# A change to a kernel

A Trainium2 kernel in raw Bass. Each change is traced through the code before it is run; then its result is given, and at the end why.

## The inputs

From the reference program:

~~~python
kernel_name = 'mk_adj_resnorm_d2_adj_64_b86e5b'
_drawn_inputs = setup_inputs
def setup_inputs(seed: int = 0):
    np.random.seed(seed)
    _w = jnp.asarray
    def _rec_inputs():
        import jax
        import jax.numpy as jnp
        _gk = jax.random.key(seed)
        x = -9.806e-05 + 1 * jax.random.normal(jax.random.fold_in(_gk, 1), (8192, 64), jnp.float32)
        _a = jax.random.bernoulli(jax.random.fold_in(_gk, 2), 0.00195312, (8192, 8192))
        adj = _a.astype(jnp.int32)
        return x, adj
    x, adj = _rec_inputs()
    def _L0_gnn_setup():
        import jax, jax.numpy as jnp
        import numpy as np
        ALPHA = 0.2
        NEG_BIG = -9000000000000000.0
        key = jax.random.key(seed)
        k1, k2, k3, k4, k5 = jax.random.split(key, 5)
        N, M, F_in, F_out = (8192, 8192, 64, 64)
        item_embs = jax.random.normal(k1, (N, F_in), dtype=jnp.float32)
        entity_embs = jax.random.normal(k2, (M, F_in), dtype=jnp.float32)
        adj = jax.random.randint(k3, (N, M), 0, 2, dtype=jnp.int32)
        W = jax.random.normal(k4, (F_in, F_out), dtype=jnp.float32)
        a = jax.random.normal(k5, (2 * F_out, 1), dtype=jnp.float32)
        return {'item_embs': item_embs, 'entity_embs': entity_embs, 'adj': adj, 'W': W, 'a': a}
    _L0_gnn_all = _L0_gnn_setup()
    _L0_gnn_in = {k: v for k, v in _L0_gnn_all.items() if k in ('entity_embs', 'W', 'a', )}
    del _L0_gnn_all
    def _L1_gnn_setup():
        import jax, jax.numpy as jnp
        import numpy as np
        N = 20000
        F = 64
        O = 64
        key = jax.random.key(seed)
        k1, k2, k3 = jax.random.split(key, 3)
        x = jax.random.normal(k1, (N, F), dtype=jnp.float32)
        adj = jax.random.randint(k2, (N, N), 0, 2, dtype=jnp.int32)
        stdv = float(np.sqrt(6.0 / (2 * F + O)))
        weight = jax.random.uniform(k3, (2 * F, O), dtype=jnp.float32, minval=-stdv, maxval=stdv)
        bias = jnp.zeros((O,), dtype=jnp.float32)
        return {'x': x, 'adj': adj, 'weight': weight, 'bias': bias}
    _L1_gnn_all = _L1_gnn_setup()
    _L1_gnn_in = {k: v for k, v in _L1_gnn_all.items() if k in ('weight', 'bias', )}
    del _L1_gnn_all
    return {
        "x": x,
        "adj": adj,
        "L0_gnn_entity_embs": _L0_gnn_in["entity_embs"],
        "L0_gnn_W": _L0_gnn_in["W"],
        "L0_gnn_a": _L0_gnn_in["a"],
        "L1_gnn_weight": _L1_gnn_in["weight"],
        "L1_gnn_bias": _L1_gnn_in["bias"],
    }
def setup_inputs(seed=0):
    import zlib
    import numpy as np
    out = dict(_drawn_inputs(seed))
    spreads = {'L1_gnn_bias': (0.0, 0.1)}
    factors = {}
    for name, (base, spread) in spreads.items():
        noise = np.random.default_rng([zlib.crc32(name.encode()), seed]).standard_normal(out[name].shape)
        drawn = base * np.exp(spread * noise) if base else spread * noise
        out[name] = jnp.asarray(drawn.astype(out[name].dtype))
    for name, factor in factors.items():
        out[name] = (out[name] * factor).astype(out[name].dtype)
    return out
~~~

## The kernel

This version passes the check below. Parts that the changes do not touch are left out, as marked.

~~~python
from contextlib import ExitStack
import concourse.bass as bass
from concourse import mybir
F32 = mybir.dt.float32
BF16 = mybir.dt.bfloat16
F16 = mybir.dt.float16
I16 = mybir.dt.int16
I32 = mybir.dt.int32
FP8 = mybir.dt.float8e4
ALU = mybir.AluOpType
ACT = mybir.ActivationFunctionType
AX = mybir.AxisListType
RMAX = bass.bass_isa.ReduceOp.max
P = 128
N = 8192
F = 64
TILES = N // P
IB = 1024
BLOCKS = N // IB
IT = IB // P
PAIR = 2
PAIRS = 4
OCT = PAIR * PAIRS
UNIT = 32
OPU = UNIT // OCT
OPB = TILES // OCT
OCTS = BLOCKS * OPB
RING = 6
PW = PAIR * IB
FE = F + 1
XW = 2 * F + 2
XU = 2 * F + 1
BIG = float(2 ** 17)
SLOPE = 0.2
REST = 1.0 - SLOPE
CODES = 32760.0
LO = 2048.0
EPS = 1e-5
FREE = 2
HALF = 512
def gnn_program(nc, x_t, adj_t, ent_t, w_t, a_col, wt1, bias1, out):
    s_row = nc.dram_tensor("s_row", (TILES, P), F32, kind="Internal").ap()
    edges = nc.dram_tensor("edges", (OCTS * PAIRS, P, PW // 2), I16, kind="Internal").ap()
    x16_d = nc.dram_tensor("x16_d", (BLOCKS, P, IT * XW), F16, kind="Internal").ap()
    x1_d = nc.dram_tensor("x1_d", (BLOCKS, P, IT * F), F32, kind="Internal").ap()
    ctx = ExitStack()
    with ctx:
        def sb(name, shape, dt):
            return ctx.enter_context(nc.sbuf_tensor(name, shape, dt))
        def sem(name):
            return ctx.enter_context(nc.semaphore(name))
        off = sb("off", [P, RING * OCT * IB], BF16)
# ... lines 53 to 56 left out
        prob = sb("prob", [P, 2, IB], F32)
        ent = sb("ent", [P, TILES, FE], F32)
        s_bc = sb("s_bc", [P, 2 * IB], F32)
        rows = sb("rows", [3, 2, IB], BF16)
# ... lines 61 to 63 left out
        t_hi = sb("t_hi", [P, TILES], F32)
        ident = sb("ident", [P, P], F32)
        ident16 = sb("ident16", [P, P], BF16)
        negbig = sb("negbig", [P, P], BF16)
        onesr = sb("onesr", [3, P], BF16)
# ... lines 69 to 73 left out
        mom = sb("mom", [P, 8, IT], F32)
# ... lines 75 to 79 left out
        maxes = sb("maxes", [P, 2, IT], F32)
        decay = sb("decay", [P, IT], F32)
        acc0 = sb("acc0", [P, IT, FE], F32)
        acc1 = sb("acc1", [P, IT, FE], F32)
        xblk = sb("xblk", [P, IT, F], F32)
        ya = sb("ya", [P, IT, F], F32)
        yb = sb("yb", [P, IT, F], F32)
# ... lines 87 to 93 left out
        e_all = off[:, 2 * TILES * F:4 * TILES * F].bitcast(F32).rearrange("p (t f) -> p t f", f=F)
        tmp = off[:, 4 * TILES * F:6 * TILES * F].bitcast(F32).rearrange("p (t f) -> p t f", f=F)
        EW = OCT * IB
        edge2 = off[:, 0:OPB * EW // 2].bitcast(FP8).rearrange("p (v n) -> p v n", v=OPB)
        x16_all = adjb[:, 0:3, :].rearrange("p a b -> p (a b)")[:, 0:TILES * XW // 2].bitcast(F16)\
            .rearrange("p (b t w) -> p b t w", b=BLOCKS, t=IT)
        bestf = cand[:, :].bitcast(F32)
        agg = ent[:, 0:18, :].rearrange("p a b -> p (a b)")[:, 0:9 * XU].rearrange("p (t w) -> p t w", t=9)
        nx = prob[:, 0, :].rearrange("p (t w) -> p t w", t=IT)
        nxT = prob[:, 1, :]
        ps = ctx.enter_context(nc.psum_tensor("ps", [P, 8, HALF], F32))
        score = [ps[:, 2 * n:2 * n + 2, :].rearrange("p a b -> p (a b)") for n in range(2)]
        sums = ps[:, 4:6, 0:4 * FE].rearrange("p a (t w) -> p a t w", t=4)
        sums_flat = ps[:, 4:6, 0:4 * FE]
        turn = ps[:, 6:8, :].rearrange("p a (t w) -> p (a t) w", w=P)
        turn16 = ps[0:3 * IT, 6, 0:HALF].bitcast(BF16)[:, 0:P]
        agg_ps = [ps[:, 3 * n:3 * n + 3, 0:3 * XU] for n in range(2)]
# ... lines 111 to 121 left out
        sbc_ld = sem("sbc_ld")
# ... lines 123 to 129 left out
        oct_done = sem("oct_done")
# ... lines 131 to 133 left out
        epi_a = sem("epi_a")
# ... lines 135 to 140 left out
        rows_ld = sem("rows_ld")
        rows_due = sem("rows_due")
        shift_in = sem("shift_in")
        decay_in = sem("decay_in")
        relu_in = sem("relu_in")
        score_in = sem("score_in")
        prob_in = sem("prob_in")
        sums_free = sem("sums_free")
        xblk_ld = sem("xblk_ld")
        elu_in = sem("elu_in")
        elu_out = sem("elu_out")
        var_in = sem("var_in")
# ... lines 153 to 155 left out
        x1_st = sem("x1_st")
        x1_free = sem("x1_free")
        e2_ld = [sem(f"e2_ld{v}") for v in range(OPB)]
        x2_ld = [sem(f"x2_ld{b}") for b in range(BLOCKS)]
        e2_used = sem("e2_used")
        agg_free = sem("agg_free")
        nx_ld = sem("nx_ld")
        nx_in = sem("nx_in")
        nx_x_in = sem("nx_x_in")
# ... lines 165 to 168 left out
        out_st = sem("out_st")
        block = ctx.enter_context(nc.Block())
        def whole(ap):
            return ap.rearrange("a p n -> (a p) n")
        def over_f(ap):
            return ap.unsqueeze(2).to_broadcast([P, IT, F])
        def over_t(ap):
            return ap.unsqueeze(1).to_broadcast([P, IT, F])
        def pair_of(o, k):
            return off[:, bass.ds((o % RING) * (OCT * IB) + k * PW, PW)]
        def edge_load(sp, b, v):
            sp.dma_start(edge2[:, v, :].bitcast(I16).rearrange("p (k n) -> p k n", k=PAIRS),
                         edges[bass.ds(b * (OPB * PAIRS) + v * PAIRS, PAIRS)]
                         .rearrange("k p n -> p k n")).then_inc(e2_ld[v], 16)
        @block.sync
        def _(sp):
            sp.dma_start(e_all, ent_t.rearrange("p (t f) -> p t f", f=F)).then_inc(ld_in, 16)
            sp.dma_start(w_s[:], w_t).then_inc(ld_in, 16)
            sp.dma_start(a_s[:], a_col).then_inc(ld_in, 16)
# ... lines 188 to 201 left out
            for k in range(PAIRS):
                sp.wait_ge(pair_done, (OCTS - 1) * PAIRS + k + 1)
                sp.dma_start(edges[(OCTS - 1) * PAIRS + k], edge[:, k, :].bitcast(I16)).then_inc(edge_st[k], 16)
            for b in range(BLOCKS):
                if b == BLOCKS - 1:
                    sp.wait_ge(oct_done, OCTS)
                    for k in range(PAIRS):
                        sp.wait_ge(edge_st[k], 16 * OCTS)
                    for v in range(OPB):
                        edge_load(sp, 0, v)
                sp.wait_ge(x16_st, 16 * (b + 1))
                sp.dma_start(x16_all[:, b], x16_d[b].rearrange("p (t w) -> p t w", t=IT)).then_inc(x2_ld[b], 16)
            with sp.Fori(1, BLOCKS) as b:
                for v in range(OPB):
                    sp.wait_ge(e2_used, (b - 1) * OPB + (v + 1))
                    edge_load(sp, b, v)
        @block.gpsimd
        def _(pool):
# ... lines 220 to 258 left out
            def block_of(b, more):
                load_rows(b, 0)
                if more:
                    pool.wait_ge(sbc_ld, b * 16 + 16)
                    pool.wait_ge(oct_done, b * OPB)
                    load_s(b + 1)
                load_rows(b, 1)
                finish_x1(b - 1)
                load_x(b)
            with pool.Fori(1, BLOCKS - 1) as b:
                block_of(b, True)
            block_of(BLOCKS - 1, False)
            finish_x1(BLOCKS - 1)
            pool.wait_ge(x1_st, 16 * BLOCKS)
            for b in range(BLOCKS):
                pool.wait_ge(var_in, BLOCKS + b + 1)
                pool.tensor_tensor(mom[:, 7, :], mom[:, 6, :], half[:, :], ALU.pow).then_inc(var_out, 1)
        @block.vector
        def _(dve):
            V = nc.vector
            at = [0]
            def link(ins, sem_, base=0):
                at[0] += 1
                ins.then_inc(sem_, 1)
                dve.wait_ge(sem_, base + at[0])
            V.memset(a_bc[:].rearrange("p a b -> p (a b)"), 1.0).then_inc(prep, 1)
            V.memset(onesr[:], 1.0).then_inc(prep, 1)
            V.memset(ones[:], 1.0).then_inc(prep, 1)
            V.memset(ent[:, :, F:FE], 1.0).then_inc(prep, 1)
            V.memset(x16[:, :, 2 * F:2 * F + 1], 1.0).then_inc(prep, 1)
            V.memset(x16[:, :, 2 * F + 1:XW], 0.0).then_inc(prep, 1)
            V.memset(sums_flat, 0.0).then_inc(sums_free, 1)
            at[0] = 6
            dve.wait_ge(pool_c, 3)
            V.tensor_scalar(negbig[:], ident[:], -BIG, None, ALU.mult).then_inc(prep, 1)
            V.tensor_copy(ident16[:], ident[:]).then_inc(prep, 1)
            at[0] = 8
            dve.wait_ge(prep, 8)
# ... lines 297 to 302 left out
            def over_tiles(ap):
                return ap.unsqueeze(1).to_broadcast([P, TILES, F])
# ... lines 305 to 323 left out
            link(V.tensor_scalar(t_hi[:], t_lo[:], REST, None, ALU.mult), prep)
            V.tensor_scalar(t_lo[:], t_lo[:], SLOPE, None, ALU.mult).then_inc(const_in, 1)
            dve.wait_ge(pe_prep, 3)
            link(V.tensor_scalar(mean_e[:], ps[:, 6, 2 * F:3 * F], 1.0 / N, None, ALU.mult), prep)
            def sweep_a(o, c, oo, ring_free=True, first=False):
                if ring_free:
                    dve.wait_ge(oct_done, o - (RING - 1))
                for k in range(PAIRS):
                    if not first:
                        dve.wait_ge(edge_st[k], o * 16)
                    dve.wait_ge(adj_ld[k], o * 16 + 16)
                    pair = pair_of(o, k)
                    V.tensor_scalar(pair, adjb[:, k, :], 0.0, None, ALU.is_le).then_inc(off_in, 1)
                    V.tensor_scalar(edge[:, k, :], adjb[:, k, :], 1.0, None, ALU.is_equal,
                                    saturate=False).then_inc(pair_done, 1)
                    dve.wait_ge(off_in, o * PAIRS + (k + 1))
                    if not first or k:
                        dve.wait_ge(best_up, o * PAIRS + k)
                    for n in range(PAIR):
                        tile_off = off[:, bass.ds((o % RING) * (OCT * IB) + (k * PAIR + n) * IB, IB)]
                        jt = (c * OPU + oo) * OCT + (k * PAIR + n)
                        V.tensor_scalar(cand[:, n * IB:(n + 1) * IB], tile_off, 0.0,
                                        code[:, bass.ds(jt, 1)], ALU.is_equal, ALU.mult).then_inc(cand_in, 1)
                    dve.wait_ge(cand_in, o * OCT + (k + 1) * PAIR)
                    V.tensor_tensor(best[:], best[:], cand[:], ALU.max).then_inc(best_up, 1)
            STATS = 8
            def stats(b, c):
                u = 2 * b + c
                at[0] = 0
                def step(ins):
                    link(ins, stat_step, u * STATS)
                dve.wait_ge(best_up, (u + 1) * (OPU * PAIRS))
                V.tensor_tensor(bestf, best[:, 0:IB], best[:, IB:PW], ALU.max).then_inc(best_in, 1)
                dve.wait_ge(best_T, u + 1)
                step(V.tensor_reduce(stat[:, 0, :], turn, AX.X, ALU.max))
                step(V.tensor_scalar(stat[:, 1, :], stat[:, 0, :], small[:, 5:6], small[:, 7:8],
                                     ALU.mult, ALU.add))
                s_b = s_col[:, bass.ds(b * IT, IT)]
                step(V.tensor_tensor(stat[:, 2, :], stat[:, 1, :], s_b, ALU.add))
                step(V.scalar_tensor_tensor(maxes[:, c, :], stat[:, 2, :], SLOPE, stat[:, 2, :],
                                            ALU.mult, ALU.max))
                step(V.scalar_tensor_tensor(stat[:, 3, :], s_b, SLOPE, maxes[:, c, :],
                                            ALU.mult, ALU.subtract))
                step(V.tensor_copy(parts[:, 0, :], stat[:, 3, :]))
                step(V.tensor_tensor(stat[:, 4, :], stat[:, 3, :], parts[:, 0, :], ALU.subtract))
                step(V.tensor_copy(parts[:, 1, :], stat[:, 4, :]))
                V.tensor_tensor(parts[:, 2, :], stat[:, 4, :], parts[:, 1, :], ALU.subtract).then_inc(parts_in, 1)
                if c == 1:
                    V.tensor_tensor(shift[:], maxes[:, 0, :], maxes[:, 1, :], ALU.subtract).then_inc(shift_in, 1)
                dve.wait_ge(parts_T, u + 1)
                if not (isinstance(u, int) and u == 0):
                    dve.wait_ge(rows_ld, u * 16)
                V.tensor_copy(partT[:, :], turn16).then_inc(partT_in, 1)
                assert at[0] == STATS
            def evac0(b):
                dve.wait_ge(oct_done, b * OPB + OPU)
                V.tensor_copy(acc0[:, :, :].rearrange("p (a t) w -> p a t w", a=2), sums).then_inc(epi_a, 1)
                dve.wait_ge(epi_a, b + 1)
                V.memset(sums_flat, 0.0).then_inc(sums_free, 1)
            EPI = 16
            def evac1(b, zero):
                at[0] = 0
                def step(ins):
                    link(ins, epi_step, b * EPI)
                dve.wait_ge(decay_in, b + 1)
                step(V.tensor_tensor(acc0[:, :, :], acc0[:, :, :],
                                     decay[:, :].unsqueeze(2).to_broadcast([P, IT, FE]), ALU.mult))
                dve.wait_ge(oct_done, b * OPB + OPB)
                step(V.tensor_tensor(acc1[:, :, :].rearrange("p (a t) w -> p a t w", a=2), sums,
                                     acc0[:, :, :].rearrange("p (a t) w -> p a t w", a=2), ALU.add))
                if zero:
                    V.memset(sums_flat, 0.0).then_inc(sums_free, 1)
                else:
                    for n in range(2):
                        dve.wait_ge(prob_in, BLOCKS * TILES + FREE)
                        V.memset(agg_ps[n], 0.0).then_inc(agg_free, 1)
                den = acc1[:, :, F:FE].rearrange("p t o -> p (t o)")
                step(V.tensor_scalar(mom[:, 0, :], den, 0.0, None, ALU.is_equal))
                step(V.tensor_tensor(mom[:, 1, :], den, mom[:, 0, :], ALU.add))
                step(V.reciprocal(mom[:, 2, :], mom[:, 1, :]))
                dve.wait_ge(x1_free, b + 1)
                step(V.tensor_tensor(ya[:], acc1[:, :, 0:F], over_f(mom[:, 2, :]), ALU.mult))
                step(V.tensor_tensor(yb[:], over_t(mean_e[:]), over_f(mom[:, 0, :]), ALU.mult))
                step(V.tensor_tensor(ya[:], ya[:], yb[:], ALU.add))
                dve.wait_ge(xblk_ld, b * 16 + 16)
                step(V.tensor_tensor(ya[:], ya[:], xblk[:], ALU.add))
                V.tensor_scalar(yb[:], ya[:], 0.0, None, ALU.min).then_inc(elu_in, 1)
            def norm(step, b):
                step(V.tensor_reduce(mom[:, 3, :], ya[:], AX.X, ALU.add))
# ... lines 413 to 418 left out
            def layer0_end(b):
                at[0] = 9
                def step(ins):
                    link(ins, epi_step, b * EPI)
                dve.wait_ge(elu_out, b + 1)
                step(V.scalar_tensor_tensor(ya[:], ya[:], 0.0, yb[:], ALU.max, ALU.add))
                step(V.scalar_tensor_tensor(ya[:], ya[:], -1.0, xblk[:], ALU.add, ALU.add))
                norm(step, b)
                V.tensor_tensor(ya[:], ya[:], over_f(mom[:, 7, :]), ALU.mult).then_inc(epi_b, 1)
                dve.wait_ge(epi_b, b * 3 + 1)
                V.tensor_copy(x16[:, :, 0:F], ya[:]).then_inc(epi_b, 1)
                dve.wait_ge(epi_b, b * 3 + 2)
                V.tensor_tensor(yb[:], ya[:], x16[:, :, 0:F], ALU.subtract).then_inc(epi_b, 1)
                dve.wait_ge(epi_b, b * 3 + 3)
                V.tensor_scalar(x16[:, :, F:2 * F], yb[:], LO, None, ALU.mult).then_inc(x16_in, 1)
                assert at[0] == EPI
            def clear_best(b):
                V.memset(best[:].bitcast(I32), 0).then_inc(best_clear, 1)
                dve.wait_ge(best_clear, b + 1)
# ... lines 438 to 442 left out
            for oo in range(OPU):
                sweep_a(OPU + oo, 1, oo, OPU + oo >= RING)
            stats(0, 1)
            def block_of(b):
                clear_best(b)
                sweep_a(b * OPB, 0, 0, True)
                evac0(b - 1)
                with dve.Fori(1, OPU) as oo:
                    sweep_a(b * OPB + oo, 0, oo, True)
                stats(b, 0)
                sweep_a(b * OPB + OPU, 1, 0, True)
                evac1(b - 1, True)
                with dve.Fori(1, OPU) as oo:
                    sweep_a(b * OPB + OPU + oo, 1, oo, True)
                stats(b, 1)
                layer0_end(b - 1)
            with dve.Fori(1, BLOCKS) as b:
                block_of(b)
            last = BLOCKS - 1
            evac0(last)
            evac1(last, False)
            layer0_end(last)
            FIN = 10
            def layer1_end(b, n, more):
                at[0] = 0
                def step(ins):
                    link(ins, fin_step, b * FIN)
                dve.wait_ge(e2_used, (b + 1) * OPB)
                step(V.tensor_copy(agg.rearrange("p (a t) w -> p a (t w)", a=3), agg_ps[n]))
                if more:
                    V.memset(agg_ps[n], 0.0).then_inc(agg_free, 1)
                step(V.reciprocal(mom[:, 0, :], agg[:, 0:IT, 2 * F:XU].rearrange("p t o -> p (t o)")))
                if b == 0:
                    dve.wait_ge(x1_st, 16 * BLOCKS)
                else:
                    dve.wait_ge(out_st, b * 16)
                step(V.scalar_tensor_tensor(ya[:], agg[:, 0:IT, F:2 * F], 1.0 / LO, agg[:, 0:IT, 0:F],
                                            ALU.mult, ALU.add))
                V.tensor_tensor(nx[:, :, 0:F], ya[:], over_f(mom[:, 0, :]), ALU.mult).then_inc(nx_in, 1)
                dve.wait_ge(y_ps, b + 1)
                step(V.tensor_tensor(ya[:], ps[:, 6, :].rearrange("p (t f) -> p t f", f=F), xblk[:], ALU.add))
                step(V.tensor_tensor(ya[:], ya[:], over_t(bias_s[:]), ALU.add))
                norm(step, b + BLOCKS)
                V.tensor_tensor(ya[:], ya[:], over_f(mom[:, 7, :]), ALU.mult).then_inc(out_in, 1)
                assert at[0] == FIN
            dve.wait_ge(ld_w, 32)
            for b in range(BLOCKS):
                layer1_end(b, b % 2, b + 2 < BLOCKS)
        @block.scalar
        def _(act):
            A = nc.scalar
            def octet(b, c, oo):
                o = b * OPB + (c * OPU + oo)
                srow = s_bc[:, bass.ds((b % 2) * IB, IB)]
                def relu(t):
                    jt = (c * OPU + oo) * OCT + t
                    act.wait_ge(prob_in, o * OCT + (t + 1))
                    A.activation(score[t % 2], srow, ACT.Relu, scale=REST,
                                 bias=t_hi[:, bass.ds(jt, 1)]).then_inc(relu_in, 1)
                relu(0)
                for t in range(OCT):
                    if t + 1 < OCT:
                        relu(t + 1)
                    jt = (c * OPU + oo) * OCT + t
                    act.wait_ge(score_in, o * OCT + (t + 1))
                    A.activation(prob[:, t % 2, :], score[t % 2], ACT.Exp,
                                 bias=t_lo[:, bass.ds(jt, 1)]).then_inc(prob_in, 1)
            def exp_decay(b):
                act.wait_ge(shift_in, b + 1)
                A.activation(decay[:], shift[:], ACT.Exp).then_inc(decay_in, 1)
            def exp_elu(b):
                act.wait_ge(elu_in, b + 1)
                A.activation(yb[:], yb[:], ACT.Exp).then_inc(elu_out, 1)
            def block_of(b, elu):
                act.wait_ge(sbc_ld, b * 16 + 16)
                with act.Fori(0, OPU // 2) as oo:
                    octet(b, 0, oo)
                if elu:
                    exp_elu(b - 1)
                with act.Fori(OPU // 2, OPU) as oo:
                    octet(b, 0, oo)
                exp_decay(b)
                with act.Fori(0, OPU) as oo:
                    octet(b, 1, oo)
            act.sem_inc(prob_in, FREE)
            act.wait_ge(const_in, 3)
            act.wait_ge(pe_prep, 4)
            block_of(0, False)
            with act.Fori(1, BLOCKS) as b:
                block_of(b, True)
            exp_elu(BLOCKS - 1)
            act.wait_ge(x1_st, 16 * BLOCKS)
            for b in range(BLOCKS):
                if b:
                    act.wait_ge(out_in, b)
                    act.dma_start(out[b - 1], ya[:].rearrange("p t f -> p (t f)")).then_inc(out_st, 16)
                act.dma_start(xblk[:].rearrange("p t f -> p (t f)"), x1_d[b]).then_inc(nx_ld, 16)
                act.wait_ge(nx_ld, 16 * (b + 1))
                A.copy(nx[:, :, F:2 * F], xblk[:]).then_inc(nx_x_in, 1)
                act.wait_ge(nx_T, b + 1)
                A.copy(nxT, turn.rearrange("p t w -> p (t w)")).then_inc(nxT_in, 1)
            act.wait_ge(out_in, BLOCKS)
            act.dma_start(out[BLOCKS - 1], ya[:].rearrange("p t f -> p (t f)")).then_inc(out_st, 16)
            act.wait_ge(out_st, 16 * BLOCKS)
        @block.tensor
        def _(pe):
            M = nc.tensor.matmul
# ... lines 550 to 564 left out
            def turn_best(u):
                pe.wait_ge(best_in, u + 1)
                for t in range(IT):
                    ins = nc.tensor.transpose(turn[:, t, :], bestf[:, t * P:(t + 1) * P], ident[:, :])
                ins.then_inc(best_T, 1)
            def turn_parts(u):
                pe.wait_ge(parts_in, u + 1)
                nc.tensor.transpose(turn16, parts[:, :, :].rearrange("p k t -> p (k t)"),
                                    ident16[:, :]).then_inc(parts_T, 1)
            def octet(b, c, oo, then):
                o = b * OPB + (c * OPU + oo)
                def add(t):
                    if t == 0:
                        pe.wait_ge(rows_ld, (2 * b + c) * 16 + 16)
                    pe.wait_ge(relu_in, o * OCT + (t + 1))
                    for h in range(2):
                        M(score[t % 2][:, h * HALF:(h + 1) * HALF], negbig[:, :],
                          off[:, bass.ds((o % RING) * (OCT * IB) + t * IB + h * HALF, HALF)],
                          start=False, stop=True, skip_group_check=True)
                    for h in range(2):
                        ins = M(score[t % 2][:, h * HALF:(h + 1) * HALF], onesr[:, :],
                                rows[:, c, h * HALF:(h + 1) * HALF], start=False, stop=True,
                                skip_group_check=True)
                    ins.then_inc(score_in, 1)
                def weigh(t):
                    if t == 0:
                        pe.wait_ge(sums_free, 2 * b + c + 1)
                    pe.wait_ge(prob_in, o * OCT + (t + 1 + FREE))
                    jt = (c * OPU + oo) * OCT + t
                    for n in range(IT):
                        ins = M(sums[:, n // 4, n % 4, :], prob[:, t % 2, n * P:(n + 1) * P],
                                ent[:, bass.ds(jt, 1), :].rearrange("p a w -> p (a w)"),
                                start=False, stop=True, skip_group_check=True)
                    if t == OCT - 1:
                        ins.then_inc(oct_done, 1)
                add(0)
                for t in range(OCT):
                    if t + 1 < OCT:
                        add(t + 1)
                    weigh(t)
                    if t in then:
                        then[t]()
            def unit(b, c, more):
                u = 2 * b + c
                with pe.Fori(0, OPU - 1) as oo:
                    octet(b, c, oo, {})
                octet(b, c, OPU - 1, {1: lambda: turn_best(u + 1), 4: lambda: turn_parts(u + 1)} if more else {})
            turn_best(0)
            turn_parts(0)
            with pe.Fori(0, BLOCKS - 1) as b:
                unit(b, 0, True)
                unit(b, 1, True)
            unit(BLOCKS - 1, 0, True)
            unit(BLOCKS - 1, 1, False)
            def edges_of(b, n, then):
                pe.wait_ge(agg_free, b + 1)
                for v in range(OPB):
                    pe.wait_ge(e2_ld[v], b * 16 + 16)
                    pe.wait_ge(x2_ld[v], 16)
                    for t in range(OCT):
                        for m in range(IT):
                            ins = M(agg_ps[n][:, m // 3, (m % 3) * XU:(m % 3 + 1) * XU],
                                    edge2[:, v, t * IB + m * P:t * IB + (m + 1) * P],
                                    x16_all[:, v, t, 0:XU], start=False, stop=True, skip_group_check=True)
                    ins.then_inc(e2_used, 1)
                    if v in then:
                        then[v]()
            def turn_nx(b):
                pe.wait_ge(nx_in, b + 1)
                pe.wait_ge(nx_x_in, b + 1)
                for m in range(IT):
                    ins = nc.tensor.transpose(turn[:, m, :], nx[:, m, :], ident[:, :])
                ins.then_inc(nx_T, 1)
            def apply_weight(b):
                pe.wait_ge(nxT_in, b + 1)
                for m in range(IT):
                    ins = M(ps[:, 6, m * F:(m + 1) * F], nxT[:, m * P:(m + 1) * P], wt_s[:, :],
                            start=True, stop=True)
                ins.then_inc(y_ps, 1)
            edges_of(0, 0, {})
            for b in range(1, BLOCKS):
                edges_of(b, b % 2, {3: lambda: turn_nx(b - 1), 5: lambda: apply_weight(b - 1)})
            turn_nx(BLOCKS - 1)
            apply_weight(BLOCKS - 1)
def kernel(x, adj, L0_gnn_entity_embs, L0_gnn_W, L0_gnn_a, L1_gnn_weight, L1_gnn_bias):
# ... lines 650 to 652 left out
    def tiled(a):
        return np.ascontiguousarray(np.asarray(a).reshape(TILES, P, F).transpose(1, 0, 2)).reshape(P, TILES * F)
# ... lines 655 to 665 left out
    args = [nc.dram_tensor(k, a.shape, mybir.dt.from_np(a.dtype), kind="ExternalInput").ap()
            for k, a in arrays.items()]
    out = nc.dram_tensor("out", (BLOCKS, P, IT * F), F32, kind="ExternalOutput").ap()
# ... lines 669 to 672 left out
~~~

## The check

Each version is built for the chip and then run in the instruction-level simulator with its race detector on. The run must end, and the outputs must be finite and agree with the reference within bounds. A version can fail by a data race, a semaphore race, a deadlock, NaN or inf, wrong values, a read of memory that it has not written, or a refusal by the build. The simulator fills memory that was never written with NaN and refuses most reads of bytes that still belong to an earlier tile.

## Change 1, to the kernel above

~~~diff
--- before.py
+++ after.py
@@ -80,7 +80,7 @@
         maxes = sb("maxes", [P, 2, IT], F32)
         decay = sb("decay", [P, IT], F32)
         acc0 = sb("acc0", [P, IT, FE], F32)
-        acc1 = sb("acc1", [P, IT, FE], F32)
+        accT = sb("accT", [FE, IB], F32)
         xblk = sb("xblk", [P, IT, F], F32)
         ya = sb("ya", [P, IT, F], F32)
         yb = sb("yb", [P, IT, F], F32)
@@ -94,7 +94,9 @@
         e_all = off[:, 2 * TILES * F:4 * TILES * F].bitcast(F32).rearrange("p (t f) -> p t f", f=F)
         tmp = off[:, 4 * TILES * F:6 * TILES * F].bitcast(F32).rearrange("p (t f) -> p t f", f=F)
         EW = OCT * IB
-        edge2 = off[:, 0:OPB * EW // 2].bitcast(FP8).rearrange("p (v n) -> p v n", v=OPB)
+        slot2 = [(OCTS - RING + v // 2) % RING for v in range(OPB)]
+        edge2 = [off[:, slot2[v] * EW + v % 2 * (EW // 2):slot2[v] * EW + (v % 2 + 1) * (EW // 2)].bitcast(FP8)
+                 for v in range(OPB)]
         x16_all = adjb[:, 0:3, :].rearrange("p a b -> p (a b)")[:, 0:TILES * XW // 2].bitcast(F16)\
             .rearrange("p (b t w) -> p b t w", b=BLOCKS, t=IT)
         bestf = cand[:, :].bitcast(F32)
@@ -103,8 +105,7 @@
         nxT = prob[:, 1, :]
         ps = ctx.enter_context(nc.psum_tensor("ps", [P, 8, HALF], F32))
         score = [ps[:, 2 * n:2 * n + 2, :].rearrange("p a b -> p (a b)") for n in range(2)]
-        sums = ps[:, 4:6, 0:4 * FE].rearrange("p a (t w) -> p a t w", t=4)
-        sums_flat = ps[:, 4:6, 0:4 * FE]
+        sums = ps[0:FE, 4:6, :].rearrange("p a b -> p (a b)")
         turn = ps[:, 6:8, :].rearrange("p a (t w) -> p (a t) w", w=P)
         turn16 = ps[0:3 * IT, 6, 0:HALF].bitcast(BF16)[:, 0:P]
         agg_ps = [ps[:, 3 * n:3 * n + 3, 0:3 * XU] for n in range(2)]
@@ -145,7 +146,8 @@
         relu_in = sem("relu_in")
         score_in = sem("score_in")
         prob_in = sem("prob_in")
-        sums_free = sem("sums_free")
+        acc_in = sem("acc_in")
+        acc_T = sem("acc_T")
         xblk_ld = sem("xblk_ld")
         elu_in = sem("elu_in")
         elu_out = sem("elu_out")
@@ -177,7 +179,7 @@
         def pair_of(o, k):
             return off[:, bass.ds((o % RING) * (OCT * IB) + k * PW, PW)]
         def edge_load(sp, b, v):
-            sp.dma_start(edge2[:, v, :].bitcast(I16).rearrange("p (k n) -> p k n", k=PAIRS),
+            sp.dma_start(edge2[v].bitcast(I16).rearrange("p (k n) -> p k n", k=PAIRS),
                          edges[bass.ds(b * (OPB * PAIRS) + v * PAIRS, PAIRS)]
                          .rearrange("k p n -> p k n")).then_inc(e2_ld[v], 16)
         @block.sync
@@ -204,10 +206,10 @@
                 sp.dma_start(edges[(OCTS - 1) * PAIRS + k], edge[:, k, :].bitcast(I16)).then_inc(edge_st[k], 16)
             for b in range(BLOCKS):
                 if b == BLOCKS - 1:
-                    sp.wait_ge(oct_done, OCTS)
                     for k in range(PAIRS):
                         sp.wait_ge(edge_st[k], 16 * OCTS)
                     for v in range(OPB):
+                        sp.wait_ge(oct_done, OCTS - RING + v // 2 + 1)
                         edge_load(sp, 0, v)
                 sp.wait_ge(x16_st, 16 * (b + 1))
                 sp.dma_start(x16_all[:, b], x16_d[b].rearrange("p (t w) -> p t w", t=IT)).then_inc(x2_ld[b], 16)
@@ -270,8 +272,8 @@
             block_of(BLOCKS - 1, False)
             finish_x1(BLOCKS - 1)
             pool.wait_ge(x1_st, 16 * BLOCKS)
-            for b in range(BLOCKS):
-                pool.wait_ge(var_in, BLOCKS + b + 1)
+            with pool.Fori(0, BLOCKS) as b:
+                pool.wait_ge(var_in, b + (BLOCKS + 1))
                 pool.tensor_tensor(mom[:, 7, :], mom[:, 6, :], half[:, :], ALU.pow).then_inc(var_out, 1)
         @block.vector
         def _(dve):
@@ -287,7 +289,6 @@
             V.memset(ent[:, :, F:FE], 1.0).then_inc(prep, 1)
             V.memset(x16[:, :, 2 * F:2 * F + 1], 1.0).then_inc(prep, 1)
             V.memset(x16[:, :, 2 * F + 1:XW], 0.0).then_inc(prep, 1)
-            V.memset(sums_flat, 0.0).then_inc(sums_free, 1)
             at[0] = 6
             dve.wait_ge(pool_c, 3)
             V.tensor_scalar(negbig[:], ident[:], -BIG, None, ALU.mult).then_inc(prep, 1)
@@ -326,9 +327,9 @@
             dve.wait_ge(pe_prep, 3)
             link(V.tensor_scalar(mean_e[:], ps[:, 6, 2 * F:3 * F], 1.0 / N, None, ALU.mult), prep)
             def sweep_a(o, c, oo, ring_free=True, first=False):
-                if ring_free:
-                    dve.wait_ge(oct_done, o - (RING - 1))
                 for k in range(PAIRS):
+                    if ring_free:
+                        dve.wait_ge(score_in, (o - RING) * OCT + (k + 1) * PAIR)
                     if not first:
                         dve.wait_ge(edge_st[k], o * 16)
                     dve.wait_ge(adj_ld[k], o * 16 + 16)
@@ -376,33 +377,25 @@
                 V.tensor_copy(partT[:, :], turn16).then_inc(partT_in, 1)
                 assert at[0] == STATS
             def evac0(b):
-                dve.wait_ge(oct_done, b * OPB + OPU)
-                V.tensor_copy(acc0[:, :, :].rearrange("p (a t) w -> p a t w", a=2), sums).then_inc(epi_a, 1)
+                dve.wait_ge(acc_T, 2 * b + 1)
+                V.tensor_copy(acc0[:, :, :], turn[:, :, 0:FE]).then_inc(epi_a, 1)
                 dve.wait_ge(epi_a, b + 1)
-                V.memset(sums_flat, 0.0).then_inc(sums_free, 1)
             EPI = 16
-            def evac1(b, zero):
+            def evac1(b):
                 at[0] = 0
                 def step(ins):
                     link(ins, epi_step, b * EPI)
                 dve.wait_ge(decay_in, b + 1)
                 step(V.tensor_tensor(acc0[:, :, :], acc0[:, :, :],
                                      decay[:, :].unsqueeze(2).to_broadcast([P, IT, FE]), ALU.mult))
-                dve.wait_ge(oct_done, b * OPB + OPB)
-                step(V.tensor_tensor(acc1[:, :, :].rearrange("p (a t) w -> p a t w", a=2), sums,
-                                     acc0[:, :, :].rearrange("p (a t) w -> p a t w", a=2), ALU.add))
-                if zero:
-                    V.memset(sums_flat, 0.0).then_inc(sums_free, 1)
-                else:
-                    for n in range(2):
-                        dve.wait_ge(prob_in, BLOCKS * TILES + FREE)
-                        V.memset(agg_ps[n], 0.0).then_inc(agg_free, 1)
-                den = acc1[:, :, F:FE].rearrange("p t o -> p (t o)")
+                dve.wait_ge(acc_T, 2 * b + 2)
+                step(V.tensor_tensor(acc0[:, :, :], turn[:, :, 0:FE], acc0[:, :, :], ALU.add))
+                den = acc0[:, :, F:FE].rearrange("p t o -> p (t o)")
                 step(V.tensor_scalar(mom[:, 0, :], den, 0.0, None, ALU.is_equal))
                 step(V.tensor_tensor(mom[:, 1, :], den, mom[:, 0, :], ALU.add))
                 step(V.reciprocal(mom[:, 2, :], mom[:, 1, :]))
                 dve.wait_ge(x1_free, b + 1)
-                step(V.tensor_tensor(ya[:], acc1[:, :, 0:F], over_f(mom[:, 2, :]), ALU.mult))
+                step(V.tensor_tensor(ya[:], acc0[:, :, 0:F], over_f(mom[:, 2, :]), ALU.mult))
                 step(V.tensor_tensor(yb[:], over_t(mean_e[:]), over_f(mom[:, 0, :]), ALU.mult))
                 step(V.tensor_tensor(ya[:], ya[:], yb[:], ALU.add))
                 dve.wait_ge(xblk_ld, b * 16 + 16)
@@ -445,14 +438,16 @@
             stats(0, 1)
             def block_of(b):
                 clear_best(b)
-                sweep_a(b * OPB, 0, 0, True)
+                with dve.Fori(0, 2) as oo:
+                    sweep_a(b * OPB + oo, 0, oo, True)
                 evac0(b - 1)
-                with dve.Fori(1, OPU) as oo:
+                with dve.Fori(2, OPU) as oo:
                     sweep_a(b * OPB + oo, 0, oo, True)
                 stats(b, 0)
-                sweep_a(b * OPB + OPU, 1, 0, True)
-                evac1(b - 1, True)
-                with dve.Fori(1, OPU) as oo:
+                with dve.Fori(0, 2) as oo:
+                    sweep_a(b * OPB + OPU + oo, 1, oo, True)
+                evac1(b - 1)
+                with dve.Fori(2, OPU) as oo:
                     sweep_a(b * OPB + OPU + oo, 1, oo, True)
                 stats(b, 1)
                 layer0_end(b - 1)
@@ -460,19 +455,22 @@
                 block_of(b)
             last = BLOCKS - 1
             evac0(last)
-            evac1(last, False)
+            dve.wait_ge(prob_in, BLOCKS * TILES + FREE)
+            V.memset(agg_ps[0], 0.0).then_inc(agg_free, 1)
+            dve.wait_ge(acc_in, 2 * BLOCKS)
+            V.memset(agg_ps[1], 0.0).then_inc(agg_free, 1)
+            evac1(last)
             layer0_end(last)
             FIN = 10
-            def layer1_end(b, n, more):
+            def layer1_end(b, n, first=False):
                 at[0] = 0
                 def step(ins):
                     link(ins, fin_step, b * FIN)
                 dve.wait_ge(e2_used, (b + 1) * OPB)
                 step(V.tensor_copy(agg.rearrange("p (a t) w -> p a (t w)", a=3), agg_ps[n]))
-                if more:
-                    V.memset(agg_ps[n], 0.0).then_inc(agg_free, 1)
+                V.memset(agg_ps[n], 0.0).then_inc(agg_free, 1)
                 step(V.reciprocal(mom[:, 0, :], agg[:, 0:IT, 2 * F:XU].rearrange("p t o -> p (t o)")))
-                if b == 0:
+                if first:
                     dve.wait_ge(x1_st, 16 * BLOCKS)
                 else:
                     dve.wait_ge(out_st, b * 16)
@@ -486,61 +484,87 @@
                 V.tensor_tensor(ya[:], ya[:], over_f(mom[:, 7, :]), ALU.mult).then_inc(out_in, 1)
                 assert at[0] == FIN
             dve.wait_ge(ld_w, 32)
-            for b in range(BLOCKS):
-                layer1_end(b, b % 2, b + 2 < BLOCKS)
+            layer1_end(0, 0, True)
+            layer1_end(1, 1)
+            with dve.Fori(1, BLOCKS // 2) as two:
+                for n in range(2):
+                    layer1_end(two * 2 + n, n)
         @block.scalar
         def _(act):
             A = nc.scalar
-            def octet(b, c, oo):
-                o = b * OPB + (c * OPU + oo)
-                srow = s_bc[:, bass.ds((b % 2) * IB, IB)]
-                def relu(t):
+            def relu(b, c, oo, t):
+                act.wait_ge(prob_in, (b * OPB + (c * OPU + oo)) * OCT + (t + 1))
+                jt = (c * OPU + oo) * OCT + t
+                A.activation(score[t % 2], s_bc[:, bass.ds((b % 2) * IB, IB)], ACT.Relu, scale=REST,
+                             bias=t_hi[:, bass.ds(jt, 1)]).then_inc(relu_in, 1)
+            def octet(b, c, oo, after, then):
+                for t in range(OCT):
                     jt = (c * OPU + oo) * OCT + t
-                    act.wait_ge(prob_in, o * OCT + (t + 1))
-                    A.activation(score[t % 2], srow, ACT.Relu, scale=REST,
-                                 bias=t_hi[:, bass.ds(jt, 1)]).then_inc(relu_in, 1)
-                relu(0)
-                for t in range(OCT):
-                    if t + 1 < OCT:
-                        relu(t + 1)
-                    jt = (c * OPU + oo) * OCT + t
-                    act.wait_ge(score_in, o * OCT + (t + 1))
+                    act.wait_ge(score_in, (b * OPB + (c * OPU + oo)) * OCT + (t + 1))
                     A.activation(prob[:, t % 2, :], score[t % 2], ACT.Exp,
                                  bias=t_lo[:, bass.ds(jt, 1)]).then_inc(prob_in, 1)
+                    if t in then:
+                        then[t]()
+                    if t + 2 < OCT:
+                        relu(b, c, oo, t + 2)
+                    elif after:
+                        if t + 2 == OCT and after[1] == 0 and c == 1:
+                            act.wait_ge(sbc_ld, after[0] * 16 + 16)
+                        relu(*after, t + 2 - OCT)
+            def evac(u):
+                act.wait_ge(oct_done, u * OPU + OPU)
+                if not (isinstance(u, int) and u == 0):
+                    act.wait_ge(acc_T, u)
+                A.copy(accT[:, :], sums).then_inc(acc_in, 1)
             def exp_decay(b):
                 act.wait_ge(shift_in, b + 1)
                 A.activation(decay[:], shift[:], ACT.Exp).then_inc(decay_in, 1)
             def exp_elu(b):
                 act.wait_ge(elu_in, b + 1)
                 A.activation(yb[:], yb[:], ACT.Exp).then_inc(elu_out, 1)
-            def block_of(b, elu):
-                act.wait_ge(sbc_ld, b * 16 + 16)
-                with act.Fori(0, OPU // 2) as oo:
-                    octet(b, 0, oo)
-                if elu:
-                    exp_elu(b - 1)
-                with act.Fori(OPU // 2, OPU) as oo:
-                    octet(b, 0, oo)
-                exp_decay(b)
-                with act.Fori(0, OPU) as oo:
-                    octet(b, 1, oo)
+            def unit(b, c, after):
+                u = 2 * b + c
+                if isinstance(u, int) and u == 0:
+                    octet(b, c, 0, (b, c, 1), {})
+                else:
+                    octet(b, c, 0, (b, c, 1), {0: lambda: evac(u - 1)})
+                with act.Fori(1, OPU - 1) as oo:
+                    octet(b, c, oo, (b, c, oo + 1), {})
+                if c == 1:
+                    octet(b, c, OPU - 1, after, {0: lambda: exp_decay(b)})
+                elif isinstance(b, int) and b == 0:
+                    octet(b, c, OPU - 1, after, {})
+                else:
+                    octet(b, c, OPU - 1, after, {0: lambda: exp_elu(b - 1)})
             act.sem_inc(prob_in, FREE)
             act.wait_ge(const_in, 3)
             act.wait_ge(pe_prep, 4)
-            block_of(0, False)
-            with act.Fori(1, BLOCKS) as b:
-                block_of(b, True)
-            exp_elu(BLOCKS - 1)
-            act.wait_ge(x1_st, 16 * BLOCKS)
-            for b in range(BLOCKS):
-                if b:
+            act.wait_ge(sbc_ld, 16)
+            last = BLOCKS - 1
+            relu(0, 0, 0, 0)
+            relu(0, 0, 0, 1)
+            unit(0, 0, (0, 1, 0))
+            with act.Fori(0, last) as b:
+                unit(b, 1, (b + 1, 0, 0))
+                unit(b + 1, 0, (b + 1, 1, 0))
+            unit(last, 1, None)
+            evac(2 * last + 1)
+            exp_elu(last)
+            def layer1(b, first=False):
+                if not first:
                     act.wait_ge(out_in, b)
-                    act.dma_start(out[b - 1], ya[:].rearrange("p t f -> p (t f)")).then_inc(out_st, 16)
-                act.dma_start(xblk[:].rearrange("p t f -> p (t f)"), x1_d[b]).then_inc(nx_ld, 16)
-                act.wait_ge(nx_ld, 16 * (b + 1))
+                    act.dma_start(whole(out[bass.ds(b - 1, 1)]), ya[:].rearrange("p t f -> p (t f)"))\
+                        .then_inc(out_st, 16)
+                act.dma_start(xblk[:].rearrange("p t f -> p (t f)"), whole(x1_d[bass.ds(b, 1)]))\
+                    .then_inc(nx_ld, 16)
+                act.wait_ge(nx_ld, b * 16 + 16)
                 A.copy(nx[:, :, F:2 * F], xblk[:]).then_inc(nx_x_in, 1)
                 act.wait_ge(nx_T, b + 1)
                 A.copy(nxT, turn.rearrange("p t w -> p (t w)")).then_inc(nxT_in, 1)
+            act.wait_ge(x1_st, 16 * BLOCKS)
+            layer1(0, True)
+            with act.Fori(1, BLOCKS) as b:
+                layer1(b)
             act.wait_ge(out_in, BLOCKS)
             act.dma_start(out[BLOCKS - 1], ya[:].rearrange("p t f -> p (t f)")).then_inc(out_st, 16)
             act.wait_ge(out_st, 16 * BLOCKS)
@@ -571,51 +595,66 @@
                 pe.wait_ge(parts_in, u + 1)
                 nc.tensor.transpose(turn16, parts[:, :, :].rearrange("p k t -> p (k t)"),
                                     ident16[:, :]).then_inc(parts_T, 1)
-            def octet(b, c, oo, then):
+            def turn_sums(u):
+                pe.wait_ge(acc_in, u + 1)
+                for t in range(IT):
+                    ins = nc.tensor.transpose(turn[:, t, 0:FE], accT[:, t * P:(t + 1) * P], ident[0:FE, 0:FE])
+                ins.then_inc(acc_T, 1)
+            def add(b, c, oo, t):
                 o = b * OPB + (c * OPU + oo)
-                def add(t):
-                    if t == 0:
-                        pe.wait_ge(rows_ld, (2 * b + c) * 16 + 16)
-                    pe.wait_ge(relu_in, o * OCT + (t + 1))
-                    for h in range(2):
-                        M(score[t % 2][:, h * HALF:(h + 1) * HALF], negbig[:, :],
-                          off[:, bass.ds((o % RING) * (OCT * IB) + t * IB + h * HALF, HALF)],
-                          start=False, stop=True, skip_group_check=True)
-                    for h in range(2):
-                        ins = M(score[t % 2][:, h * HALF:(h + 1) * HALF], onesr[:, :],
-                                rows[:, c, h * HALF:(h + 1) * HALF], start=False, stop=True,
-                                skip_group_check=True)
-                    ins.then_inc(score_in, 1)
-                def weigh(t):
-                    if t == 0:
-                        pe.wait_ge(sums_free, 2 * b + c + 1)
+                pe.wait_ge(relu_in, o * OCT + (t + 1))
+                for h in range(2):
+                    M(score[t % 2][:, h * HALF:(h + 1) * HALF], negbig[:, :],
+                      off[:, bass.ds((o % RING) * (OCT * IB) + t * IB + h * HALF, HALF)],
+                      start=False, stop=True, skip_group_check=True)
+                for h in range(2):
+                    ins = M(score[t % 2][:, h * HALF:(h + 1) * HALF], onesr[:, :],
+                            rows[:, c, h * HALF:(h + 1) * HALF], start=False, stop=True,
+                            skip_group_check=True)
+                ins.then_inc(score_in, 1)
+            def octet(b, c, oo, after, then, fresh=False):
+                o = b * OPB + (c * OPU + oo)
+                for t in range(OCT):
+                    if t + 1 < OCT:
+                        add(b, c, oo, t + 1)
+                    elif after:
+                        if oo is last_oo:
+                            pe.wait_ge(rows_ld, (2 * b + c) * 16 + 32)
+                        add(*after, 0)
+                    if fresh and t == 0 and not (isinstance(b, int) and 2 * b + c == 0):
+                        pe.wait_ge(acc_in, 2 * b + c)
                     pe.wait_ge(prob_in, o * OCT + (t + 1 + FREE))
                     jt = (c * OPU + oo) * OCT + t
-                    for n in range(IT):
-                        ins = M(sums[:, n // 4, n % 4, :], prob[:, t % 2, n * P:(n + 1) * P],
-                                ent[:, bass.ds(jt, 1), :].rearrange("p a w -> p (a w)"),
-                                start=False, stop=True, skip_group_check=True)
+                    for h in range(2):
+                        ins = M(sums[:, h * HALF:(h + 1) * HALF],
+                                ent[:, jt, :], prob[:, t % 2, h * HALF:(h + 1) * HALF],
+                                start=fresh and t == 0, stop=True, skip_group_check=True)
                     if t == OCT - 1:
                         ins.then_inc(oct_done, 1)
-                add(0)
-                for t in range(OCT):
-                    if t + 1 < OCT:
-                        add(t + 1)
-                    weigh(t)
                     if t in then:
                         then[t]()
-            def unit(b, c, more):
+            last_oo = OPU - 1
+            def unit(b, c, after):
                 u = 2 * b + c
-                with pe.Fori(0, OPU - 1) as oo:
-                    octet(b, c, oo, {})
-                octet(b, c, OPU - 1, {1: lambda: turn_best(u + 1), 4: lambda: turn_parts(u + 1)} if more else {})
+                first = isinstance(u, int) and u == 0
+                octet(b, c, 0, (b, c, 1), {} if first else {3: lambda: turn_sums(u - 1)}, fresh=True)
+                for oo in range(1, OPU - 1):
+                    octet(b, c, oo, (b, c, oo + 1), {})
+                octet(b, c, last_oo, after, {0: lambda: turn_best(u + 1), 4: lambda: turn_parts(u + 1)} if after else {})
             turn_best(0)
             turn_parts(0)
-            with pe.Fori(0, BLOCKS - 1) as b:
-                unit(b, 0, True)
-                unit(b, 1, True)
-            unit(BLOCKS - 1, 0, True)
-            unit(BLOCKS - 1, 1, False)
+            last = BLOCKS - 1
+            for n in range(12):
+                M(turn[:, 4:8, :].rearrange("p t w -> p (t w)"), negbig[:, :], off[:, 0:HALF],
+                  start=True, stop=True, skip_group_check=True)
+            pe.wait_ge(rows_ld, 16)
+            add(0, 0, 0, 0)
+            unit(0, 0, (0, 1, 0))
+            with pe.Fori(0, last) as b:
+                unit(b, 1, (b + 1, 0, 0))
+                unit(b + 1, 0, (b + 1, 1, 0))
+            unit(last, 1, None)
+            turn_sums(2 * last + 1)
             def edges_of(b, n, then):
                 pe.wait_ge(agg_free, b + 1)
                 for v in range(OPB):
@@ -624,7 +663,7 @@
                     for t in range(OCT):
                         for m in range(IT):
                             ins = M(agg_ps[n][:, m // 3, (m % 3) * XU:(m % 3 + 1) * XU],
-                                    edge2[:, v, t * IB + m * P:t * IB + (m + 1) * P],
+                                    edge2[v][:, t * IB + m * P:t * IB + (m + 1) * P],
                                     x16_all[:, v, t, 0:XU], start=False, stop=True, skip_group_check=True)
                     ins.then_inc(e2_used, 1)
                     if v in then:
@@ -641,9 +680,13 @@
                     ins = M(ps[:, 6, m * F:(m + 1) * F], nxT[:, m * P:(m + 1) * P], wt_s[:, :],
                             start=True, stop=True)
                 ins.then_inc(y_ps, 1)
+            def behind(b):
+                return {3: lambda: turn_nx(b), 5: lambda: apply_weight(b)}
             edges_of(0, 0, {})
-            for b in range(1, BLOCKS):
-                edges_of(b, b % 2, {3: lambda: turn_nx(b - 1), 5: lambda: apply_weight(b - 1)})
+            with pe.Fori(0, BLOCKS // 2 - 1) as two:
+                edges_of(two * 2 + 1, 1, behind(two * 2))
+                edges_of(two * 2 + 2, 0, behind(two * 2 + 1))
+            edges_of(BLOCKS - 1, 1, behind(BLOCKS - 2))
             turn_nx(BLOCKS - 1)
             apply_weight(BLOCKS - 1)
 def kernel(x, adj, L0_gnn_entity_embs, L0_gnn_W, L0_gnn_a, L1_gnn_weight, L1_gnn_bias):
~~~

### Trace

1. The diff, hunk by hunk.
- `acc1` [P,8,65] goes; `accT` [65,1024] F32 arrives.
- `edge2` becomes eight views in `off`, placed by `slot2`.
- `sums` becomes ps[0:65, banks 4-5], 1024 columns.
- `sums_free` goes; `acc_in` and `acc_T` arrive.
- `edge_load` and the sp waits: one `oct_done` wait per v.
- pool: the final `pow` loop becomes a Fori.
- DVE prep: the sums memset goes.
- `sweep_a`: the ring wait moves to `score_in`, per pair.
- `evac0`/`evac1` read `turn` (banks 6-7) on `acc_T`. They run after two sweeps of a unit.
- The agg memsets move before `evac1(last)`; the layer 1 loops are rolled.
- ACT: relu runs two tiles ahead; `evac` copies sums to accT; decay and elu exps move.
- PE: `turn_sums`, swapped weigh operands, cross-octet `add`, 12 warm-up matmuls, rolled edges loop.

2. Edge slots. OCT=8, OPU=4, OPB=8, OCTS=64, RING=6. slot2 is (58+v//2)%6, that is 4,4,5,5,0,0,1,1. Octets 58, 59, 60 and 61 sit in slots 4, 5, 0 and 1, and v=0 waits `oct_done` >= 59, v=7 >= 62. Each half is 4096 bf16 elements, 8192 fp8 bytes, one octet's codes. DVE's own `cand` reads of those octets precede `stats`, hence `rows_ld`, hence the PE octets. No later octet uses these slots (58+6=64). Closed.

3. Ring wait. For o=6, k=0, DVE waits `score_in` >= 2, so PE has read tiles 0 and 1 of octet 0; k=3 waits for 8. For o=63 the wait is 57*8+2 and up. `score_in` is attached to the last matmul of a tile, and by the Trainium skill's TensorE page matmuls complete in program order. The warm-up reads of `off[:, 0:HALF]` come before the first `add`, so `score_in` covers them too. Those reads find octet 0's data, since `turn_best(0)` waits for `best_in`. Closed.

4. Do the warm-up writes hit a live bank? `turn[:, 4:8, :]` is bank 7. DVE's reduce of `turn` precedes `parts_in`, which `turn_parts(0)` waited for. The `turn16` read is in bank 6. Closed.

5. New sums matmul: lhsT `ent[:, jt, :]` [128,65], rhs prob [128,512], output [65,512], one bank each. jt is a Python number because oo is unrolled on PE. `start=fresh and t == 0` holds for h=0 (bank 4) and h=1 (bank 5), once each per unit, so both banks are overwritten at the unit's start, then accumulated. No removed memset is missed. The later agg matmuls accumulate onto zeros whatever the bits are.

6. Evacuation. For u=1, PE's last octet of unit 0 gives `oct_done` 4. ACT, after exp 0 of unit 1, waits `oct_done` >= 4 and copies sums, giving `acc_in` 1. PE waits `acc_in` >= 1 before weigh 0 of unit 1. Can it cycle? PE's `add(*after, 0)` needs, besides the `rows_ld` wait in front of it, only the relu issued at t=6 of the preceding octet, so weigh 7 is reached before `evac` needs it. The accT rewrite in evac(u) waits `acc_T` >= u, so turn_sums(u-1) has read it. The first dynamic evac waits for 0, which holds. Closed.

7. ACT/PE tile pipeline. relu t+2 waits `prob_in` >= o*8+t+3, exactly exp t with FREE=2. exp t+2 overwrites prob[t%2] after `score_in` t+2, whose matmuls follow weigh t on PE; across octets, add 1 of the next follows weigh 7. rows_ld for the next unit is (u+2)*16, right for unit u+1. `sbc_ld` is waited when `after[1] == 0 and c == 1`.

8. Blocking waits. exp_elu(b-1) in unit (b,0) needs evac1(b-1). DVE reaches that after stats(b,0) and octets 8b+4 and 8b+5, which need scores of octets 8b-2 and 8b-1, already made. `acc_T` >= 2b comes from octet 0 of unit 2b. exp_decay(b) needs stats(b,1), which PE serves in the last octet of unit 2b. No cycle appears. `finish_x1`, `load_rows` and `load_x` are left out; no guess is made at them.

9. Who protects `turn` from the next writer? Middle block b=3:
- turn_sums(4) writes in unit 5; evac0(2) reads on `acc_T` >= 5. The next writer is turn_best(6), which waits `best_in` >= 7. DVE gives that in stats(3,0), after evac0(2). Ordered.
- turn_sums(5) follows `rows_ld` of unit 6, thus after the partT copy of `turn16`. evac1(2) reads it; the next writer turn_best(7) waits `best_in` 8, from stats(3,1), after evac1(2). Ordered.
Thus the protection of evac0's read is the `best_in` of the next block's stats.

10. Last block. turn_sums(14) writes `turn[:, t, 0:FE]` in unit 15, octet 0, t=3, and gives `acc_T` 15. DVE's `evac0(last)` waits `acc_T` >= 15 and runs `V.tensor_copy(acc0[:, :, :], turn[:, :, 0:FE])`. Unit 15 is called with `after` None, so there is no turn_best(16). The next writer is `turn_sums(2 * last + 1)`, writing the same columns of banks 6 and 7.
Its wait is `acc_in` >= 16, from ACT evac(15), whose waits are `oct_done` >= 64 and `acc_T` >= 15. Both are PE increments. Does anything on that path include DVE's copy?

11. The path traced back. PE in unit 15 waits relu_in, prob_in and acc_in, all from ACT, and `rows_ld` for unit 15 was met earlier. ACT in unit 15 waits score_in, prob_in, in evac(14) `oct_done` and `acc_T` (both PE increments), and `shift_in` >= 8; the latter is given in stats(7,1), before evac0(7). Its last `elu_in` wait is 7, from evac1(6), also earlier. DVE's copy increments only `epi_a`, which only DVE waits for in the printed code. The removed `sums_free` had tied DVE's evacuation to PE; nothing does so here. The agg_free wait of `edges_of(0, ...)` comes after turn_sums(15).
So the DVE read of `turn` and the PE rewrite are unordered. PE normally has about three octets between them, which makes an overlap in time unlikely, but no semaphore states it.

12. Remaining places. The agg_ps[0] memset waits for `prob_in` 514, the end of all score reads; agg_ps[1] (banks 3-5) also waits `acc_in` 16. Extra memsets in layer1_end(6) and (7) touch banks with no later matmul. accT transposes use [65,128] with `ident[0:FE, 0:FE]`, outputs [128,65]; the operands are legal. accT adds about 2 KiB net. Layer 1's rolled values (2,3 / 4,5 / 6,7 on DVE; edges 1..6 then 7 on PE) match the old ones.

13. Weighing. Arithmetic, bits, ring slots and progress hold up. The one fault is WAR on PSUM banks 6-7 between `evac0(last)` and turn_sums(15), with no happens-before edge on any schedule. A detector that follows semaphores should report it; one that looks only at overlap in time might not. The forecast is a data race.

Verdict before the run: it fails with a data race (chance of passing: 17 in 100).

### Result

The version failed with a data race.

~~~text
PsumBankConflict: PSUM bank conflict (core 0): PE WRITE(ps) and the earlier DVE READ(ps) both use PSUM bank 6, partitions 0-31, and nothing orders them: the earlier instruction is DVE instruction #1665 and engine PE is only synchronized with DVE instructions through #1652.
Prior Instruction I-1833 : DVE TensorCopy wait:S[acc_T]>=15 out=[dt.float32@acc0_set:[[520, 128], [1, 520]]] in=[dt.float32@ps_set+3072:[[4096, 128], [128, 8], [1, 65]]]  update:S[epi_a]++1
Current Instruction I-5236 :  PE Matmult wait:S[acc_in]>=16 out=[dt.float32@ps_set+3072:[[4096, 128], [1, 65]]] in=[dt.float32@ident_set:[[128, 65], [1, 65]], dt.float32@accT_set:[[1024, 65], [1, 128]]] start_tensor_calc=True stop_tensor_calc=True is_transpose=True tile_size=(128, 128) tile_position=(0, 0) 
  Fil
~~~

## Trying a fix

Steps 10 and 11 found this fault: the DVE TensorCopy on acc_T>=15 is evac0(last), and the PE Matmult on acc_in>=16 is turn_sums(15), in bank 6. A repair can make PE wait for the eighth epi_a, the copy's own completion; every earlier rewrite is already ordered.

~~~diff
--- before.py
+++ after.py
@@ -655,4 +655,5 @@
                 unit(b + 1, 0, (b + 1, 1, 0))
             unit(last, 1, None)
+            pe.wait_ge(epi_a, BLOCKS)
             turn_sums(2 * last + 1)
             def edges_of(b, n, then):
~~~

evac0 raises epi_a once per block, so a count of 8 is reached only by the copy of evac0(last). That copy needs acc_T 15, given in octet 0 of unit 15, before the new wait, so no cycle arises. evac1(last) reads turn before nx_in releases turn_nx(0). The remaining risks are a left-out use of epi_a and a second fault in the rolled layer 1 loops or edge slots that this stop hid. Chance of passing: 84 in 100.

The patched version passed the check.

The pass confirms that the missing order between the last `evac0` copy and PE's final transposes was what failed the check, and that the new wait ends the run without deadlock; the patched version was not run on a chip. It cures the fault and keeps change 1 whole. It gives up only the freedom of `turn_sums(15)` to start before that copy completes. The same wait before ACT's copy in `evac(15)` would also order the pair, but earlier than needed.

## Why change 1 failed

The rule is the checker's, and the Trainium skill's PSUM page also requires it: semaphore-guard PSUM by bank × quadrant. Before change 1, `evac0` read banks 4-5, and its memset raised `sums_free`, which PE awaited.

An overlap on a chip would raise PSUM_COLLISION and spoil data, and a late read would take the wrong sums. More than three octets on PE make a hit unlikely.

The trace in hindsight. Steps 10 and 11 decided it, and step 9 rightly found that in a middle block `best_in` orders the reads of `turn`. The result settles step 13's doubt about the detector: it reports missing order, not just overlap in time. The patched version's pass agrees with steps 2 to 8 and 12, but as a whole: no run tested one of those hunks alone. Step 8 left the bodies of `finish_x1`, `load_rows` and `load_x` open; the pass shows that the run ends with them as they are.

To carry over. When an evacuation moves to a PSUM area that several PE transposes share, and its free-semaphore is removed, find for each read the next PE writer and a wait that includes that read. Do it separately for the last block, where the writer that usually carries the wait may not be issued.
